# Macaron block: routed experts, self-attention, routed experts over sixteen sequences

A Trainium2 kernel in raw Bass, and a series of changes to it. Each change is traced through the code, then its result is given.

The kernel routes all tokens to eight experts through DRAM, runs attention over 16 batches of 256 tokens, and routes each batch to a second round of experts. Every engine walks `batch(0)` to `batch(17)` through `run`, with the middle twelve in a `Fori`, and on every engine but SyncE each batch has eight pair steps `p`. Batch `b` overlaps the attention of `b`, the output projection and normalisation of `b - 1`, the routing of `b - 2` and the preparation of `b + 1`. The PSUM bank PJ is shared in turn by the kinds "g", "logit", "rank", "o", "o_back", "yT" and "tT", and `take` makes TensorE wait for the previous kind's reader. Semaphore counts order everything else between the engines.

## The inputs

The reference program's inputs, by name, type and shape:

~~~text
L0_attn_x: float32 [16, 256, 128]
L0_attn_w_q: float32 [16, 128, 64]
L0_attn_w_k: float32 [16, 128, 64]
L0_attn_w_v: float32 [16, 128, 64]
L0_attn_w_o: float32 [1024, 128]
L0_ffn_gate_weight: float32 [8, 128]
L0_ffn_ln_gamma: float32 [128]
L0_ffn_ln_beta: float32 [128]
L0_ffn_wi: float32 [8, 128, 512]
L0_ffn_wo: float32 [8, 512, 128]
L0_ffn_conf_w1: float32 [64, 128]
L0_ffn_conf_b1: float32 [64]
L0_ffn_conf_w2: float32 [1, 64]
L0_ffn_conf_b2: float32 [1]
L0_ffn_comp_w: float32 [1, 128]
L0_ffn_comp_b: float32 [1]
~~~

## The kernel

This version passes the check below. Parts that the changes do not touch are left out, as marked.

~~~python
import numpy as np
import concourse.bass as bass
from concourse import mybir
from contextlib import ExitStack
F32 = mybir.dt.float32
F32R = mybir.dt.float32r
BF16 = mybir.dt.bfloat16
I32 = mybir.dt.int32
ALU = mybir.AluOpType
ACT = mybir.ActivationFunctionType
AX = mybir.AxisListType
P = 128
D = 128
NB, SEQ = 16, 256
NT = NB * SEQ // P
NH, DK = 16, 64
NPAIR = NH // 2
NE, FF = 8, 512
CAP = 256
SLOTS = NE * CAP
NI = FF // P
GT = 8
NG = NT // GT
BT = SEQ // P
EPS = 1e-5
SCALE = 1.0 / float(np.sqrt(DK))
NOSLOT = 2 * SLOTS
ROW_RES, ROW_ID, ROW_WT, ROW = D, 2 * D, 2 * D + 1, 2 * D + 2
NOTOK = 2 * NT * P
def macaron_kernel(nc, x, w_qT, w_kT, w_v, w_o, gate, gamma, beta, wi, wo, ident_in, before_in, ebase_in, rev_in,
                   noslot_in, tokid_in, empty_in, out):
    ctx = ExitStack()
    with ctx:
        def sb(name, shape, dt=F32):
            return ctx.enter_context(nc.sbuf_tensor(name, shape, dt))
        def sem(name):
            return ctx.enter_context(nc.semaphore(name))
        X = sb("X", [P, NT, D])
# ... lines 39 to 80 left out
            def __call__(self, name, i):
                return self.tiles[name][i if self.ring > 1 else 0]
# ... lines 83 to 101 left out
        def behind(q, k):
            at0 = NI * CAP + k * BT * D
            return shared[q][:, at0:at0 + BT * D].rearrange("p (t d) -> p t d", d=D)
# ... lines 105 to 111 left out
        V = X[:, 0:16, :].rearrange("p (t c) d -> p t (c d)", t=BT)
# ... lines 113 to 123 left out
        SC = [[ctx.enter_context(nc.psum_tensor(f"SC{i}{c}", [P, 512], F32)) for c in range(2)] for i in range(2)]
        PT = [ctx.enter_context(nc.psum_tensor(f"PT{h}", [P, 512], F32)) for h in range(2)]
        PJ = ctx.enter_context(nc.psum_tensor("PJ", [P, 512], F32))
        Z = ctx.enter_context(nc.psum_tensor("Z", [P, 512], F32))
        disp = [nc.dram_tensor(f"disp{f}", [SLOTS, ROW], F32, kind="Internal").ap() for f in range(2)]
        x1_dram = nc.dram_tensor("x1_dram", [NT * P, D], F32, kind="Internal").ap()
# ... lines 130 to 134 left out
        R = []
# ... lines 136 to 160 left out
        ABANK = [SC[1][0], SC[1][1], PT[0], PT[1]]
        def heads4(t, q):
            return t[:, 8 * (q // 2):8 * (q // 2) + 8, :].rearrange("p (k two) d -> p k two d", two=2)[:, :, q % 2, :]
        def four(bank):
            return bank[:].rearrange("p (k d) -> p k d", k=4)
        def bc(ap, n):
            return ap.unsqueeze(2).to_broadcast([P, ap.shape[1], n])
        N_VAR = 7
        def dve_var(dve, stats, chain_sem, mean, diff, m2, vare, var, base):
# ... lines 170 to 176 left out
            dve.wait_ge(chain_sem, k + 4)
            nc.vector.scalar_tensor_tensor(var, m2, 1.0 / D, diff, ALU.mult, ALU.add).then_inc(chain_sem, 1)
            dve.wait_ge(chain_sem, k + 6)
            nc.vector.tensor_scalar(vare, var, EPS, None, ALU.add).then_inc(chain_sem, 1)
        def is_first(i, n=1):
            return isinstance(i, int) and i < n
        def route_stats(dve, f, i, xs):
            r, s, n = rt[f], R[f], rt[f].n
            for j in range(n):
                ins = nc.vector.bn_stats(r("st", i)[:, j, :], xs[:, j, :])
            ins.then_inc(s["first"], 1)
            dve.wait_ge(s["first"], i + 1)
            b, vars_ = i * (N_VAR + 2), r("vars", i)
            dve_var(dve, r("st", i), s["stats"], r("mean", i)[:], r("diff", i)[:], r("m2", i)[:], vars_[:, 0:n],
                    r("var", i)[:], b)
            dve.wait_ge(s["stats"], b + N_VAR)
            nc.vector.reciprocal(r("rvar", i)[:], vars_[:, 0:n]).then_inc(s["stats"], 1)
            dve.wait_ge(s["stats"], b + N_VAR + 1)
            nc.vector.tensor_tensor(r("ratio", i)[:], r("rvar", i)[:], r("var", i)[:], ALU.mult) \
                .then_inc(s["stats"], 1)
            dve.wait_ge(s["stats"], b + N_VAR + 2)
            nc.vector.tensor_scalar(vars_[:, n:2 * n], r("ratio", i)[:], EPS, None, ALU.add) \
                .then_inc(s["var_ready"], 1)
        def route_rstd(pool, f, i):
            r, s = rt[f], R[f]
            pool.wait_ge(s["var_ready"], i + 1)
            nc.gpsimd.tensor_tensor(r("rstd", i)[:], r("vars", i)[:], mhalf[:, 0:2 * r.n], ALU.pow) \
                .then_inc(s["rstd_ready"], 1)
        def route_norm(dve, f, i, xs, ids):
            r, s, n = rt[f], R[f], rt[f].n
            row = r("row", i)
            mean, rst = r("mean", i), r("rst", i)
            rs, rs2 = r("rstd", i)[:, 0:n], r("rstd", i)[:, n:2 * n]
            amul, cadd = r("amul", i), r("cadd", i)
            dve.wait_ge(s["rstd_ready"], i + 1)
            nc.vector.tensor_tensor(rst[:], rs, rs2, ALU.mult).then_inc(s["norm"], 1)
            nc.vector.tensor_scalar(amul[:], rs, 0.5, 1.0, ALU.mult, ALU.add).then_inc(s["aff"], 1)
            nc.vector.scalar_tensor_tensor(cadd[:], rs, -0.5, mean[:], ALU.mult, ALU.mult).then_inc(s["aff"], 1)
            dve.wait_ge(s["norm"], i + 1)
            if r.ring == 1 and not is_first(i):
                dve.wait_ge(s["scattered"], i * n * 16)
                dve.wait_ge(s["stored"], i * 16)
            for j in range(n):
                ins = nc.vector.tensor_scalar(row[:, j, 0:D], xs[:, j, :], mean[:, j:j + 1], rst[:, j:j + 1],
                                              ALU.subtract, ALU.mult)
            ins.then_inc(s["tok_done"], 1)
            nc.vector.tensor_copy(row[:, :, ROW_ID], ids).then_inc(s["id_set"], 1)
        def read_logits(dve, f, i, logits):
            dve.wait_ge(R[f]["logit_ps"], i + 1)
            nc.vector.tensor_copy(rt[f]("lg", i)[:], logits).then_inc(R[f]["logit_read"], 1)
        def route_pick(dve, f, i):
            r, s, n = rt[f], R[f], rt[f].n
            b = i * 4
            lg, cand, hotf = r("lg", i)[:], r("cand", i)[:], r("hotf", i)[:]
            dve.wait_ge(s["logit_read"], i + 1)
            nc.vector.tensor_reduce(r("lmax", i)[:], lg, AX.X, ALU.max).then_inc(s["hots"], 1)
            dve.wait_ge(s["hots"], b + 1)
            nc.vector.tensor_tensor(r("dlt", i)[:], lg, bc(r("lmax", i)[:], NE), ALU.subtract) \
                .then_inc(s["delta_ready"], 1)
            dve.wait_ge(s["delta_ready"], i + 1)
            nc.vector.scalar_tensor_tensor(cand, r("dlt", i)[:], 0.0, rev[:].unsqueeze(1).to_broadcast([P, n, NE]),
                                           ALU.is_ge, ALU.mult).then_inc(s["hots"], 1)
            dve.wait_ge(s["hots"], b + 2)
            nc.vector.tensor_reduce(r("cmax", i)[:], cand, AX.X, ALU.max).then_inc(s["hots"], 1)
            dve.wait_ge(s["hots"], b + 3)
            nc.vector.tensor_tensor(hotf, cand, bc(r("cmax", i)[:], NE), ALU.is_equal).then_inc(s["hots"], 1)
            dve.wait_ge(s["hots"], b + 4)
            nc.vector.tensor_copy(r("hot", i)[:], hotf).then_inc(s["hot_ready"], 1)
        N_FINAL = 11
        def read_ranks(dve, f, i, ranks):
            r, n = rt[f], rt[f].n
            dve.wait_ge(R[f]["rank_ps"], i + 1)
            nc.vector.tensor_copy(r("rkp", i)[:], ranks[:, 0:n, :])
            nc.vector.tensor_copy(r("tot", i)[:], ranks[:, n, :]).then_inc(R[f]["rank_read"], 1)
        def route_final(dve, f, i):
            r, s, n = rt[f], R[f], rt[f].n
            b = i * N_FINAL
            fin, hotf, row = s["final"], r("hotf", i)[:], r("row", i)
            tt, ts, stt = nc.vector.tensor_tensor, nc.vector.tensor_scalar, nc.vector.scalar_tensor_tensor
            tt(r("bsel", i)[:], hotf, ebase[:].unsqueeze(1).to_broadcast([P, n, NE]), ALU.mult).then_inc(fin, 1)
            dve.wait_ge(s["exl_ready"], i + 1)
            nc.vector.tensor_reduce(r("den", i)[:], r("exl", i)[:], AX.X, ALU.add).then_inc(fin, 1)
            if is_first(i):
                dve.wait_ge(consts, 4)
            else:
                dve.wait_ge(s["seen_done"], i)
            dve.wait_ge(s["rank_read"], i + 1)
            tt(r("rk", i)[:], r("rkp", i)[:], r.seen[:].unsqueeze(1).to_broadcast([P, n, NE]), ALU.add).then_inc(fin, 1)
            dve.wait_ge(fin, b + 3)
            tt(r.seen[:], r("tot", i)[:], r.seen[:], ALU.add).then_inc(s["seen_done"], 1)
            tt(r("rsel", i)[:], r("rk", i)[:], hotf, ALU.mult).then_inc(fin, 1)
            nc.vector.tensor_reduce(r("base", i)[:], r("bsel", i)[:], AX.X, ALU.add).then_inc(fin, 1)
            nc.vector.reciprocal(r("rden", i)[:], r("den", i)[:]).then_inc(fin, 1)
            dve.wait_ge(fin, b + 4)
            nc.vector.tensor_reduce(r("rank", i)[:], r("rsel", i)[:], AX.X, ALU.add).then_inc(fin, 1)
            dve.wait_ge(fin, b + 7)
            ts(r("keep", i)[:], r("rank", i)[:], float(CAP), None, ALU.is_lt).then_inc(fin, 1)
            tt(r("d1", i)[:], r("rank", i)[:], r("base", i)[:], ALU.add).then_inc(fin, 1)
            dve.wait_ge(fin, b + 9)
            tt(r("d2", i)[:], r("d1", i)[:], noslot[:, 0:n], ALU.subtract).then_inc(fin, 1)
            stt(row[:, :, ROW_WT], r("keep", i)[:], 0.5, r("rden", i)[:], ALU.mult, ALU.mult).then_inc(s["id_set"], 1)
            dve.wait_ge(fin, b + 10)
            tt(r("d3", i)[:], r("d2", i)[:], r("keep", i)[:], ALU.mult).then_inc(fin, 1)
            dve.wait_ge(s["id_set"], 2 * i + 2)
            dve.wait_ge(fin, b + 11)
            tt(r("dest", i)[:], r("d3", i)[:], noslot[:, 0:n], ALU.add).then_inc(s["dest_ready"], 1)
        def route_scatter(pool, f, i):
            r, s = rt[f], R[f]
            for j in range(r.n):
                nc.gpsimd.indirect_dma_start(
                    out=disp[f][:, :], out_offset=bass.IndirectOffsetOnAxis(r("dest", i)[:, j:j + 1], 0),
                    in_=r("row", i)[:, j, :], in_offset=None, bounds_check=SLOTS - 1,
                    oob_is_err=False).then_inc(s["scattered"], 16)
# ... lines 290 to 300 left out
        UPS = [[SC[1][0], SC[1][1]], [PT[0], PT[1]]]
        DNS = [PJ, Z]
# ... lines 303 to 359 left out
        def dve_expert_out(dve, E):
# ... lines 361 to 369 left out
            ins.then_inc(eres_ready, 1)
        def pool_expert_out(pool, E, target):
            pool.wait_ge(eid_ready, E + 1)
            pool.wait_ge(eres_ready, E + 1)
            for c in range(2):
                nc.gpsimd.indirect_dma_start(
                    out=target, out_offset=bass.IndirectOffsetOnAxis(eid[E % 2][:, c:c + 1], 0),
                    in_=eres[E % 2][:, c, :], in_offset=None, bounds_check=NT * P - 1,
                    oob_is_err=False).then_inc(eres_out[E % 2], 16)
        def experts(f, take_in, up, down):
            E0 = NE * f
# ... lines 381 to 389 left out
        def sp_experts(sp, f):
            sp.wait_ge(R[f]["scattered"], NT * 16)
            for E in range(NE * f, NE * f + NE):
                sp_rows(sp, E)
# ... lines 394 to 396 left out
        NV = 4 * BT
        VPS = Z[:, SEQ:2 * SEQ]
        HALF = PJ[:, 0:SEQ]
        MIDDLE = {0: ("logit", -2), 2: ("rank", -2), 3: ("o", -1), 4: ("o_back", -1), 5: ("yT", 1), 7: ("tT", -1)}
        PJ_READ = {"g": (g_lo, NPAIR), "rank": (R[1]["rank_read"], 1), "o": (oT_ready, 1), "o_back": (o_added, 1), "yT": (yT_lo, 1),
                   "tT": (R[1]["tT_ready"], 1), "logit": (R[1]["logit_read"], 1)}
        O_TAIL = {0: range(5), 1: (5,), 2: (6,), 3: (7,)}
        def o_bank(b):
            return SC[0][0][:, 0:SEQ] if isinstance(b, int) and b == NB else HALF
        def valid(b):
            return not isinstance(b, int) or 0 <= b < NB
        def at(b, p):
            return b * NPAIR + p
        def run(eng, batch):
            batch(0, 0)
            batch(1, 1)
            with eng.Fori(1, NB // 2 - 1) as k:
                batch(2 * k, 0)
                batch(2 * k + 1, 1)
            batch(NB - 2, 0)
            batch(NB - 1, 1)
            batch(NB, 0)
            batch(NB + 1, 1)
        def seq(b):
            return slice(BT * b, BT * b + BT) if isinstance(b, int) else bass.ds(BT * b, BT)
        def back(b, p, k):
            return (b, p - k) if p >= k else (b - 1, p - k + NPAIR)
        def fwd(b, p):
            return (b, p + 1) if p + 1 < NPAIR else (b + 1, 0)
        @block.sync
        def _(sp):
            for g in range(NG):
                sp.dma_start(X[:, g * GT:(g + 1) * GT, :], xt[:, g * GT:(g + 1) * GT, :]).then_inc(x_in[g], 16)
            def empty_slots(f):
                for q in range(SLOTS // P // 4):
                    sp.dma_start(disp[f][q * 4 * P:(q + 1) * 4 * P, :].rearrange("(r p) d -> p r d", p=P),
                                 empty[:]).then_inc(disp_emptied[f], 16)
# ... lines 434 to 440 left out
            for g in range(NG):
                sp.wait_ge(R[0]["x_done"], g + 1)
                sp.dma_start(x1t[:, g * GT:(g + 1) * GT, :], rt[0]("row", g)[:, :, ROW_RES:ROW_RES + D]) \
                    .then_inc(R[0]["stored"], 16)
# ... lines 445 to 455 left out
            def load_x1(b, par):
                if not is_first(b, 2):
                    sp.wait_ge(x_plus_ya, b - 1)
                sp.dma_start(x1[par][:], x1t[:, seq(b), :]).then_inc(x1_in[par], 16)
            def batch(b, par):
                if valid(b + 2):
                    load_x1(b + 2, par)
                if valid(b - 2):
                    sp.wait_ge(R[1]["x_done"], b - 1)
                    sp.dma_start(ot[:, seq(b - 2), :], rt[1]("row", 0)[:, :, ROW_RES:ROW_RES + D]) \
                        .then_inc(R[1]["stored"], 16)
            load_x1(0, 0)
            load_x1(1, 1)
            run(sp, batch)
            sp_experts(sp, 1)
            for par in range(2):
                sp.wait_ge(eres_out[par], 32 * NE)
            sp.wait_ge(R[1]["stored"], 16 * NB)
        @block.gpsimd
        def _(pool):
            nc.gpsimd.memset(mhalf[:], -0.5).then_inc(consts, 1)
            nc.gpsimd.memset(ones[:], 1.0).then_inc(consts, 1)
            nc.gpsimd.memset(rt[0].seen[:], 0.0).then_inc(consts, 1)
            nc.gpsimd.memset(rt[1].seen[:], 0.0).then_inc(consts, 1)
            pool.wait_ge(consts, 4)
            def scatter(g):
                pool.wait_ge(R[0]["x_done"], g + 1)
                pool.wait_ge(R[0]["dest_ready"], g + 1)
                route_scatter(pool, 0, g)
            for g in range(NG):
                route_rstd(pool, 0, g)
            pool.wait_ge(disp_emptied[0], 16 * (SLOTS // P // 4))
            for g in range(NG):
                scatter(g)
            pool.wait_ge(wv_hi, 1)
            nc.gpsimd.tensor_tensor(wvl[:], wv[:], wvh[:].bitcast(F32), ALU.subtract).then_inc(wv_lo, 1)
            pool.wait_ge(R[0]["stored"], 16 * NG)
            for e in range(NE):
                pool_expert_out(pool, e, x1_dram[:, :])
            pool.wait_ge(disp_emptied[1], 16 * (SLOTS // P // 4))
            def prep_rstd(b):
                pool.wait_ge(c_chain, N_VAR * (b + 1))
                nc.gpsimd.tensor_tensor(c_rs[:], c_vare[:], mhalf[:, 0:BT], ALU.pow).then_inc(c_rstd, 1)
            def batch(b, par):
                for p in range(NPAIR):
                    zb, zp = back(b, p, 4)
                    if valid(zb):
                        pool.wait_ge(z_ready, at(zb, zp) + 1)
                        nc.gpsimd.tensor_tensor(zl[:, zp, :], zf[zp % 2][:], zh[:, zp, :].bitcast(F32),
                                                ALU.subtract).then_inc(z_lo, 1)
                    if p == 6 and valid(b - 1):
                        route_rstd(pool, 1, b - 1)
                    pb, pp = back(b, p, 1)
                    if p == 3 and valid(b - 2):
                        pool.wait_ge(R[1]["x_done"], b - 1)
                        pool.wait_ge(R[1]["dest_ready"], b - 1)
                    if valid(pb):
                        pool.wait_ge(rsum_ready, at(pb, pp) + 1)
                        q = pp % 4
                        v = prob[q][:].rearrange("p c h k -> p (c h) k")
                        nc.gpsimd.tensor_tensor(v, v, bc(rsum[q][:], SEQ), ALU.mult).then_inc(prob_ready, 1)
                    if p == 2 and valid(b + 1):
                        prep_rstd(b + 1)
                    if p == 3 and valid(b - 2):
                        route_scatter(pool, 1, 0)
            prep_rstd(0)
            run(pool, batch)
            pool.wait_ge(R[1]["stored"], 16 * NB)
            for e in range(NE):
                pool_expert_out(pool, NE + e, out.rearrange("b s d -> (b s) d"))
        @block.scalar
        def _(act):
            for tile, source in ((ident, ident_in), (tri_f, before_in), (tokid, tokid_in), (gcol, gamma), (bcol, beta),
                                 (gateT, gate), (rev, rev_in), (ebase, ebase_in), (noslot, noslot_in)):
                act.dma_start(tile[:], source).then_inc(const_in, 16)
            act.dma_start(empty[:], empty_in).then_inc(empty_in_done, 16)
            act.wait_ge(consts, 4)
            def load_exp_table(k):
                if k > 1:
                    act.wait_ge(table_loaded, k - 1)
                nc.scalar.activation(spare[:], mhalf[:, 0:1], ACT.Exp).then_inc(table_loaded, 1)
            load_exp_table(1)
            act.wait_ge(const_in, 144)
            def route_tT(f, i, banks, width):
                r, s = rt[f], R[f]
                for k, bank in enumerate(banks):
                    act.wait_ge(s["tT_ps"], len(banks) * i + k + 1)
                    nc.scalar.activation(r("tokT", i)[:].rearrange("p n q -> p (n q)")[:, k * width:(k + 1) * width],
                                         bank[:, 0:width], ACT.Identity, bias=bcol[:], scale=gcol[:]) \
                        .then_inc(s["tT_ready"], 1)
            def route_exp(f, i):
                r, s = rt[f], R[f]
                act.wait_ge(s["delta_ready"], i + 1)
                nc.scalar.activation(r("exl", i)[:], r("dlt", i)[:], ACT.Exp).then_inc(s["exl_ready"], 1)
            def residual(f, i, xs):
                amul, cadd, row = rt[f]("amul", i), rt[f]("cadd", i), rt[f]("row", i)
                act.wait_ge(R[f]["aff"], 2 * i + 2)
                for j in range(rt[f].n):
                    ins = nc.scalar.activation(row[:, j, ROW_RES:ROW_RES + D], xs[:, j, :], ACT.Identity,
                                               bias=cadd[:, j:j + 1], scale=amul[:, j:j + 1])
                ins.then_inc(R[f]["x_done"], 1)
            for g in range(NG):
                route_tT(0, g, [SC[0][0], SC[0][1]], 512)
                if g:
                    route_exp(0, g - 1)
                residual(0, g, X[:, g * GT:(g + 1) * GT, :])
            route_exp(0, NG - 1)
            act.wait_ge(watt_in, 48)
            nc.scalar.activation(wvh[:], wv[:], ACT.Copy).then_inc(wv_hi, 1)
            for q in range(4):
                act.wait_ge(a_ps, q + 1)
                nc.scalar.activation(heads4(ah, q), four(ABANK[q]), ACT.Copy).then_inc(a_hi, 1)
            for e in range(NE):
                act.wait_ge(ew_in[e], 32)
                nc.scalar.activation(ewi_hi[e][:], ewi[e], ACT.Copy).then_inc(ewi_rounded, 1)
            act.wait_ge(wo_in, 16)
            nc.scalar.activation(woh[:], wos, ACT.Copy).then_inc(wo_hi, 1)
            for E in range(NE):
                act_expert(act, E)
            def prep_hi(b, par):
                act.wait_ge(yT_ps, b + 1)
                nc.scalar.activation(yTh[par][:], HALF, ACT.Copy).then_inc(yT_hi, 1)
            def g_hi_part(b, p):
                act.wait_ge(g_ps, at(b, p) + 1)
                if not (isinstance(b, int) and at(b, p) < 2):
                    act.wait_ge(scores_ps, 2 * at(b, p) - 2)
                nc.scalar.activation(Gh[p % 2][:], PJ[:], ACT.Copy).then_inc(g_hi, 1)
            def exps(p, c):
                for h in range(2):
                    k = 2 * c + h
                    ins = nc.scalar.activation(
                        prob[p % 4][:, c, h, :], SC[p % 2][c][:, h * SEQ:(h + 1) * SEQ], ACT.Exp,
                        bias=nbias[p % 4][:, k:k + 1], scale=SCALE, accum_out=sums[p % 4][:, k:k + 1])
                ins.then_inc(exp_done, 1)
            def batch(b, par):
                for p in range(NPAIR):
                    zb, zp = back(b, p, 4)
                    if valid(zb):
                        act.wait_ge(z_ps, at(zb, zp) + 1)
                        if not is_first(zb):
                            act.wait_ge(o_ps, zb)
                        if not (isinstance(zb, int) and at(zb, zp) < 2):
                            act.wait_ge(z_lo, at(zb, zp) - 1)
                        nc.scalar.activation(zh[:, zp, :], Z[:, 0:SEQ], ACT.Copy)
                        nc.scalar.activation(zf[zp % 2][:], Z[:, 0:SEQ], ACT.Copy).then_inc(z_ready, 1)
                    nb, np_ = fwd(b, p)
                    if valid(nb):
                        g_hi_part(nb, np_)
                    pb, pp = back(b, p, 1)
                    if valid(pb):
                        act.wait_ge(bias_ready, at(pb, pp) + 1)
                        if not (isinstance(pb, int) and at(pb, pp) < 4):
                            act.wait_ge(pT_ps, 2 * at(pb, pp) - 6)
                        exps(pp, 0)
                    if valid(b):
                        act.wait_ge(v_ps, NV * b + p + 1)
                        nc.scalar.activation(V[:, p % BT, (p // BT) * SEQ:(p // BT + 1) * SEQ], VPS,
                                             ACT.Copy).then_inc(v_ready, 1)
                    if valid(pb):
                        exps(pp, 1)
                    if p == 3 and valid(b - 2):
                        residual(1, b - 2, x2)
                    if p == 3 and valid(b - 1):
                        act.wait_ge(o_ps, b)
                        nc.scalar.activation(oT.rearrange("p t d -> p (t d)"), o_bank(b), ACT.Copy) \
                            .then_inc(oT_ready, 1)
                    if p == 5 and valid(b + 1):
                        prep_hi(b + 1, 1 - par)
                    if p == 7 and valid(b - 1):
                        route_tT(1, b - 1, [HALF], SEQ)
                    tb, tp = back(b, p, 2)
                    if valid(tb):
                        act.wait_ge(pT_ps, 2 * at(tb, tp) + 1)
                        if not (isinstance(tb, int) and at(tb, tp) < 2):
                            act.wait_ge(z_ps, at(tb, tp) - 1)
                        nc.scalar.activation(probT[tp % 2][0].rearrange("p j q -> p (j q)"), PT[0][:],
                                             ACT.Copy).then_inc(pT_even, 1)
                    if p == 1 and valid(b - 2):
                        route_exp(1, b - 2)
            load_exp_table(2)
            prep_hi(0, 0)
            g_hi_part(0, 0)
            run(act, batch)
            for E in range(NE, 2 * NE):
                act_expert(act, E)
        @block.vector
        def _(dve):
            logits8 = PJ[:, 0:GT * NE].rearrange("p (n e) -> p n e", e=NE)
            ranks8 = Z[:, 0:(GT + 1) * NE].rearrange("p (n e) -> p n e", e=NE)
            def stats(g):
                dve.wait_ge(x_in[g], 16)
                route_stats(dve, 0, g, X[:, g * GT:(g + 1) * GT, :])
            def norm(g):
                route_norm(dve, 0, g, X[:, g * GT:(g + 1) * GT, :], tokid[:, g * GT:(g + 1) * GT])
            def pick(g):
                read_logits(dve, 0, g, logits8)
                route_pick(dve, 0, g)
            def final(g):
                read_ranks(dve, 0, g, ranks8)
                route_final(dve, 0, g)
# ... lines 656 to 670 left out
            dve.wait_ge(wo_hi, 1)
            nc.vector.tensor_tensor(wol[:], wos, woh[:].bitcast(F32), ALU.subtract).then_inc(wo_lo, 1)
            experts(0, lambda E: dve_expert_in(dve, E), lambda E: None, lambda E: dve_expert_out(dve, E))
            def prep_stats(b, par):
                dve.wait_ge(x1_in[par], 8 * (b - par) + 16)
                for j in range(BT):
                    ins = nc.vector.bn_stats(c_st[:, j, :], x1[par][:, j, :])
                ins.then_inc(c_stats, 1)
                dve.wait_ge(c_stats, b + 1)
                dve_var(dve, c_st, c_chain, c_mean[:], c_diff[:], c_m2[:], c_vare[:], c_var_[:],
                        b * N_VAR)
            def prep_norm(b, par):
                dve.wait_ge(c_rstd, b + 1)
                nc.vector.tensor_scalar(c_mul[:], c_rs[:], 1.0, None, ALU.add).then_inc(c_aff, 1)
                nc.vector.scalar_tensor_tensor(c_add[:], c_rs[:], -1.0, c_mean[:], ALU.mult, ALU.mult) \
                    .then_inc(c_aff, 1)
                if not is_first(b):
                    dve.wait_ge(yT_ps, b)
                for j in range(BT):
                    ins = nc.vector.tensor_scalar(ya[:, j, :], x1[par][:, j, :], c_mean[:, j:j + 1],
                                                  c_rs[:, j:j + 1], ALU.subtract, ALU.mult)
                ins.then_inc(ya_ready, 1)
            def prep_x1y(b, par):
                if not is_first(b, 2):
                    dve.wait_ge(o_added, b - 1)
                dve.wait_ge(c_aff, 2 * b + 2)
                for j in range(BT):
                    ins = nc.vector.tensor_scalar(x1y[par][:, j, :], x1[par][:, j, :], c_mul[:, j:j + 1],
                                                  c_add[:, j:j + 1], ALU.mult, ALU.add)
                ins.then_inc(x_plus_ya, 1)
            def prep_lo(b, par):
                dve.wait_ge(yT_hi, b + 1)
                nc.vector.tensor_tensor(yTl[par][:], HALF, yTh[par][:].bitcast(F32),
                                        ALU.subtract).then_inc(yT_lo, 1)
            def g_lo_part(b, p):
                dve.wait_ge(g_hi, at(b, p) + 1)
                nc.vector.tensor_tensor(Gl[p % 2][:], PJ[:], Gh[p % 2][:].bitcast(F32), ALU.subtract) \
                    .then_inc(g_lo, 1)
            def ranks_from_pj(b):
                read_ranks(dve, 1, b, PJ[:, 0:(BT + 1) * NE].rearrange("p (n e) -> p n e", e=NE))
            def batch(b, par):
                for p in range(NPAIR):
                    nb, np_ = fwd(b, p)
                    if valid(nb):
                        g_lo_part(nb, np_)
                    if valid(b):
                        g = at(b, p)
                        for c in range(2):
                            dve.wait_ge(scores_ps, 2 * g + c + 1)
                            ins = nc.vector.tensor_reduce(
                                mx[p % 4][:, 2 * c:2 * c + 2],
                                SC[p % 2][c][:].rearrange("p (h k) -> p h k", h=2), AX.X, ALU.max)
                        ins.then_inc(max_done, 1)
                        dve.wait_ge(max_done, g + 1)
                        nc.vector.tensor_scalar(nbias[p % 4][:], mx[p % 4][:], -SCALE, None,
                                                ALU.mult).then_inc(bias_ready, 1)
                    pb, pp = back(b, p, 1)
                    if valid(pb):
                        dve.wait_ge(exp_done, 2 * at(pb, pp) + 2)
                        if not (isinstance(pb, int) and at(pb, pp) < 4):
                            dve.wait_ge(prob_ready, at(pb, pp) - 3)
                        nc.vector.reciprocal(rsum[pp % 4][:], sums[pp % 4][:]).then_inc(rsum_ready, 1)
                    if p == 3 and valid(b - 2):
                        route_final(dve, 1, b - 2)
                    if p == 3 and valid(b + 1):
                        prep_norm(b + 1, 1 - par)
                    if p == 2 and valid(b - 2) and valid(b):
                        ranks_from_pj(b - 2)
                    if p == 4 and valid(b - 1):
                        if not is_first(b - 1):
                            dve.wait_ge(R[1]["x_done"], b - 1)
                        dve.wait_ge(o_back_ps, b)
                        nc.vector.tensor_tensor(x2, HALF.rearrange("p (t d) -> p t d", d=D),
                                                x1y[1 - par], ALU.add).then_inc(o_added, 1)
                    if p == 5 and valid(b + 1):
                        prep_lo(b + 1, 1 - par)
                    if p == 0 and valid(b - 2):
                        read_logits(dve, 1, b - 2, PJ[:, 0:BT * NE].rearrange("p (n e) -> p n e", e=NE))
                    tb, tp = back(b, p, 2)
                    if valid(tb):
                        dve.wait_ge(pT_ps, 2 * at(tb, tp) + 2)
                        if not (isinstance(tb, int) and at(tb, tp) < 2):
                            dve.wait_ge(z_ps, at(tb, tp) - 1)
                        nc.vector.tensor_copy(probT[tp % 2][1].rearrange("p j q -> p (j q)"),
                                              PT[1][:]).then_inc(pT_odd, 1)
                    if p == 2 and valid(b - 2) and not valid(b):
                        ranks_from_pj(b - 2)
                    if p == 0 and valid(b - 2):
                        route_pick(dve, 1, b - 2)
                    if p == 1 and valid(b + 1):
                        prep_stats(b + 1, 1 - par)
                    if p == 4 and valid(b + 1):
                        prep_x1y(b + 1, 1 - par)
                    if p == 5 and valid(b - 1):
                        dve.wait_ge(o_added, b)
                        route_stats(dve, 1, b - 1, x2)
                    if p == 6 and valid(b - 1):
                        route_norm(dve, 1, b - 1, x2, tokid[:, seq(b - 1)])
            prep_stats(0, 0)
            prep_norm(0, 0)
            prep_x1y(0, 0)
            prep_lo(0, 0)
            g_lo_part(0, 0)
# ... lines 774 to 776 left out
        def _(pe):
# ... lines 778 to 799 left out
            def ranks(g):
                pe.wait_ge(s["hot_ready"], g + 1)
                if g:
                    pe.wait_ge(s["rank_read"], g)
                pe_ranks(0, g, Z[:, 0:(GT + 1) * NE].rearrange("p (n e) -> p n e", e=NE)).then_inc(s["rank_ps"], 1)
            transposes(0)
            for g in range(NG):
# ... lines 807 to 825 left out
            def take(b, kind, u, db):
                if last[0] is not None:
                    k, lu, ldb = last[0]
                    s, per = PJ_READ[k]
                    pe.wait_ge(s, per * (b + ldb) + lu + 1)
                last[0] = (kind, u, db)
            def pe_yT(b, par):
                pe.wait_ge(ya_ready, b + 1)
                for j in range(BT):
                    ins = nc.tensor.transpose(PJ[:, j * P:(j + 1) * P], ya[:, j, :], ident[:])
                ins.then_inc(yT_ps, 1)
# ... lines 837 to 860 left out
            def pe_v(b, par, p):
                zb, zp = back(b, p, 4)
                if valid(zb):
                    pe.wait_ge(z_ready, at(zb, zp) + 1)
                elif p:
                    pe.wait_ge(v_ready, p)
                part = slice((p // BT) * SEQ, (p // BT + 1) * SEQ)
                t = slice((p % BT) * P, (p % BT + 1) * P)
                nc.tensor.matmul(VPS, yTh[par][:, t], wvh[:, part], start=True, stop=False)
                nc.tensor.matmul(VPS, yTh[par][:, t], wvl[:, part], start=False, stop=False)
                nc.tensor.matmul(VPS, yTl[par][:, t], wvh[:, part], start=False, stop=True).then_inc(v_ps, 1)
            def pe_o(b, pairs):
                o = o_bank(b)
                for k in pairs:
                    nc.tensor.matmul(o, woh[:, k, :], zh[:, k, :], start=k == 0, stop=False)
                    nc.tensor.matmul(o, wol[:, k, :], zh[:, k, :], start=False, stop=False)
                    ins = nc.tensor.matmul(o, woh[:, k, :], zl[:, k, :], start=False, stop=k == NPAIR - 1)
                return ins
            def middle(b, par, p):
                kind, db = MIDDLE[p]
                tb = b + db
                if not valid(tb):
                    return
                if kind == "yT":
                    take(b, kind, 0, db)
                    pe_yT(tb, 1 - par)
                elif kind == "o":
                    if valid(b):
                        pe.wait_ge(z_lo, at(tb, NPAIR - 1) + 1)
                        take(b, kind, 0, db)
                        pe_o(b, range(NPAIR)).then_inc(o_ps, 1)
                elif kind == "o_back":
                    pe.wait_ge(oT_ready, tb + 1)
                    take(b, kind, 0, db)
                    for c in range(BT):
                        ins = nc.tensor.transpose(PJ[:, c * P:(c + 1) * P], oT[:, c, :], ident[:])
                    ins.then_inc(o_back_ps, 1)
                elif kind == "tT":
                    pe.wait_ge(R[1]["tok_done"], tb + 1)
                    take(b, kind, 0, db)
                    for j in range(BT):
                        ins = nc.tensor.transpose(PJ[:, j * P:(j + 1) * P], rt[1]("row", 0)[:, j, 0:D], ident[:])
                    ins.then_inc(R[1]["tT_ps"], 1)
                elif kind == "logit":
                    pe.wait_ge(R[1]["tT_ready"], tb + 1)
                    take(b, kind, 0, db)
                    for j in range(BT):
                        ins = nc.tensor.matmul(PJ[:, j * NE:(j + 1) * NE], rt[1]("tokT", 0)[:, j, :], gateT[:],
                                               start=True, stop=True)
                    ins.then_inc(R[1]["logit_ps"], 1)
                elif kind == "rank":
                    pe.wait_ge(R[1]["hot_ready"], tb + 1)
                    take(b, kind, 0, db)
                    pe_ranks(1, 0, PJ[:, 0:(BT + 1) * NE].rearrange("p (n e) -> p n e", e=NE)) \
                        .then_inc(R[1]["rank_ps"], 1)
            def batch(b, par):
                for p in range(NPAIR):
                    nb, np_ = fwd(b, p)
                    if valid(nb):
                        take(b, "g", np_, 0 if p + 1 < NPAIR else 1)
                        pe_g(nb, np_, par if p + 1 < NPAIR else 1 - par)
                    if valid(b):
                        g = at(b, p)
                        pe.wait_ge(g_lo, g + 1)
                        if not (isinstance(b, int) and g < 2):
                            pe.wait_ge(exp_done, 2 * g - 2)
                        for c in range(2):
                            if c == 1:
                                pe_v(b, par, p)
                            for h in range(2):
                                o = SC[p % 2][c][:, h * SEQ:(h + 1) * SEQ]
                                q = slice(h * SEQ + c * P, h * SEQ + (c + 1) * P)
                                nc.tensor.matmul(o, Gh[p % 2][:, q], yTh[par][:], start=True, stop=False)
                                nc.tensor.matmul(o, Gh[p % 2][:, q], yTl[par][:], start=False, stop=False)
                                ins = nc.tensor.matmul(o, Gl[p % 2][:, q], yTh[par][:], start=False, stop=True)
                            ins.then_inc(scores_ps, 1)
                    pe_transpose_probs(b, p, 0)
                    if p in MIDDLE:
                        middle(b, par, p)
                    pe_transpose_probs(b, p, 1)
                    zb, zp = back(b, p, 3)
                    if valid(zb):
                        g = at(zb, zp)
                        pe.wait_ge(pT_even, g + 1)
                        pe.wait_ge(pT_odd, g + 1)
                        pe.wait_ge(v_ready, NV * zb + BT * (zp // 2 + 1))
                        if not valid(b) and zp + zb:
                            pe.wait_ge(z_ready, g)
                        if valid(b):
                            pe.wait_ge(v_ready, NV * b + p + 1)
                        for j in range(2):
                            for h in range(2):
                                ins = nc.tensor.matmul(
                                    Z[DK * h:DK * h + DK, 0:SEQ], V[:, j, (2 * zp + h) * DK:(2 * zp + h + 1) * DK],
                                    probT[zp % 2][h][:, j, :], start=j == 0, stop=j == 1)
                        ins.then_inc(z_ps, 1)
                    if valid(b - 1) and not valid(b) and p in O_TAIL:
                        pe.wait_ge(exp_done, 2 * NB * NPAIR)
                        pe.wait_ge(z_lo, at(NB - 1, O_TAIL[p][-1]) + 1)
                        ins = pe_o(b, O_TAIL[p])
                        if p == 3:
                            ins.then_inc(o_ps, 1)
                k, u, db = last[0]
                last[0] = (k, u, db - 1)
            take(0, "yT", 0, 0)
            pe_yT(0, 0)
            take(0, "g", 0, 0)
            pe_g(0, 0, 0)
            run(pe, batch)
            pe.wait_ge(R[1]["rank_read"], NB)
            experts(1, lambda E: pe_expert_in(pe, E), lambda E: pe_expert_up(pe, E), lambda E: pe_expert_down(pe, E))
_INS = ["x", "w_qT", "w_kT", "w_v", "w_o", "gate", "gamma", "beta", "wi", "wo", "ident", "before", "ebase", "rev",
        "noslot", "tokid", "empty"]
def kernel(**inputs):
# ... lines 975 to 978 left out
    data = {
# ... lines 980 to 991 left out
        "ebase": np.tile(np.arange(NE, dtype=np.float32) * CAP, (P, 1)),
        "rev": np.tile(np.arange(NE, 0, -1, dtype=np.float32), (P, 1)),
# ... lines 994 to 1000 left out
    for name in _INS:
        v = np.ascontiguousarray(data[name])
        arrays[f"in_{name}_dram"] = v
        args.append(nc.dram_tensor(f"in_{name}_dram", v.shape, mybir.dt.from_np(v.dtype), kind="ExternalInput").ap())
    out = nc.dram_tensor("out_0_dram", (NB, SEQ, D), F32, kind="ExternalOutput").ap()
# ... lines 1006 to 1009 left out
~~~

## The check

Each version is built for the chip and then run in the instruction-level simulator with its race detector on. The run must end, and the outputs must be finite and agree with the reference within bounds. A version can fail by a data race (a PSUM bank conflict among them), a semaphore race, a deadlock, NaN or inf, wrong values, a read of memory that it has not written, or a refusal by the build. The simulator fills memory that was never written with NaN and refuses most reads of bytes that still belong to an earlier tile.

## Change 1, to the kernel above

~~~diff
--- before.py
+++ after.py
@@ -869,13 +869,6 @@
                 nc.tensor.matmul(VPS, yTh[par][:, t], wvh[:, part], start=True, stop=False)
                 nc.tensor.matmul(VPS, yTh[par][:, t], wvl[:, part], start=False, stop=False)
                 nc.tensor.matmul(VPS, yTl[par][:, t], wvh[:, part], start=False, stop=True).then_inc(v_ps, 1)
-            def pe_o(b, pairs):
-                o = o_bank(b)
-                for k in pairs:
-                    nc.tensor.matmul(o, woh[:, k, :], zh[:, k, :], start=k == 0, stop=False)
-                    nc.tensor.matmul(o, wol[:, k, :], zh[:, k, :], start=False, stop=False)
-                    ins = nc.tensor.matmul(o, woh[:, k, :], zl[:, k, :], start=False, stop=k == NPAIR - 1)
-                return ins
             def middle(b, par, p):
                 kind, db = MIDDLE[p]
                 tb = b + db
@@ -885,10 +878,13 @@
                     take(b, kind, 0, db)
                     pe_yT(tb, 1 - par)
                 elif kind == "o":
-                    if valid(b):
-                        pe.wait_ge(z_lo, at(tb, NPAIR - 1) + 1)
-                        take(b, kind, 0, db)
-                        pe_o(b, range(NPAIR)).then_inc(o_ps, 1)
+                    pe.wait_ge(z_lo, at(tb, NPAIR - 1) + 1)
+                    take(b, kind, 0, db)
+                    for k in range(NPAIR):
+                        nc.tensor.matmul(HALF, woh[:, k, :], zh[:, k, :], start=k == 0, stop=False)
+                        nc.tensor.matmul(HALF, wol[:, k, :], zh[:, k, :], start=False, stop=False)
+                        ins = nc.tensor.matmul(HALF, woh[:, k, :], zl[:, k, :], start=False, stop=k == NPAIR - 1)
+                    ins.then_inc(o_ps, 1)
                 elif kind == "o_back":
                     pe.wait_ge(oT_ready, tb + 1)
                     take(b, kind, 0, db)
@@ -954,12 +950,6 @@
                                     Z[DK * h:DK * h + DK, 0:SEQ], V[:, j, (2 * zp + h) * DK:(2 * zp + h + 1) * DK],
                                     probT[zp % 2][h][:, j, :], start=j == 0, stop=j == 1)
                         ins.then_inc(z_ps, 1)
-                    if valid(b - 1) and not valid(b) and p in O_TAIL:
-                        pe.wait_ge(exp_done, 2 * NB * NPAIR)
-                        pe.wait_ge(z_lo, at(NB - 1, O_TAIL[p][-1]) + 1)
-                        ins = pe_o(b, O_TAIL[p])
-                        if p == 3:
-                            ins.then_inc(o_ps, 1)
                 k, u, db = last[0]
                 last[0] = (k, u, db - 1)
             take(0, "yT", 0, 0)
~~~

The change removes `pe_o` and the `O_TAIL` matmuls, so `middle` issues the "o" matmuls for every valid batch, the last included, into `HALF`. Two things are to be checked: whether the bank that `o_bank(b)` gives ScalarE's copy into `oT` is the one those matmuls wrote for every `b`, and whether at `b == NB` the waits on `z_lo` and in `take` can be met before PJ is overwritten.

After the diff every "o" group, at `b == 16` too, runs `nc.tensor.matmul(HALF, woh[:, k, :], zh[:, k, :], start=k == 0, stop=False)` and its two companions, so all 16 batches leave their projection in PJ. ScalarE still copies `o_bank(b)`, which is `SC[0][0][:, 0:SEQ]` when `b` is the integer 16. The last printed write there is the score matmul of pair 6 of batch 15, with `c` and `h` at 0. For batches 0 to 14 both sides name PJ; for batch 15 they do not.

At `b == 16` the matmuls wait for `z_lo` at 128, which GpSimd reaches at `p == 3` from ScalarE's `z_ready`. `take` waits for `rank_read` at 16 - 2 + 1 = 15, which `ranks_from_pj(14)` gives at `p == 2`. Both waits are met, and `o_ps` reaches 16.

That count releases the copy, which puts raw attention scores into `oT`. "o_back" transposes them, the add puts them into `x2`, and the projection in PJ is overwritten unread. Batch 15 comes out wrong.

Verdict: it gives wrong values.

Result: the version gave wrong values.

~~~text
output 0 (16, 256, 128): relative error 9.195e-01 (under 2e-2 is asked for); farthest at (15, 57, 69): 42.771358489990234 for -2.8626110553741455
~~~

## Change 2, to the kernel above

~~~diff
--- before.py
+++ after.py
@@ -617,8 +617,7 @@
                         residual(1, b - 2, x2)
                     if p == 3 and valid(b - 1):
                         act.wait_ge(o_ps, b)
-                        nc.scalar.activation(oT.rearrange("p t d -> p (t d)"), o_bank(b), ACT.Copy) \
-                            .then_inc(oT_ready, 1)
+                        nc.scalar.activation(oT.rearrange("p t d -> p (t d)"), HALF, ACT.Copy).then_inc(oT_ready, 1)
                     if p == 5 and valid(b + 1):
                         prep_hi(b + 1, 1 - par)
                     if p == 7 and valid(b - 1):
~~~

The change makes ScalarE's copy into `oT` read `HALF` for every batch, where it read the bank that `o_bank(b)` returned. Two things are to be checked: whether the bank that `pe_o` writes for each batch is the one that the copy then reads, and whether the wait on `o_ps` keeps the copy of `HALF` clear of other engines' accesses to PJ at `b == NB`.

`pe_o` writes `o = o_bank(b)`. For `b` from 1 to 15 that is `HALF`, as in the copy. At `b == 16` the `O_TAIL` matmuls write `SC[0][0][:, 0:SEQ]`, while the copy now reads PJ, which no "o" matmul of batch 15 wrote. Batch 15 would get wrong numbers, but values are compared only after the run has ended.

At `b == 16`, `p == 2`, VectorE's `ranks_from_pj(14)` reads PJ and raises `rank_read` to 15. `middle` skips "o" there, so no `take` waits for that count before the sixteenth `o_ps`. The tail at `p == 3` waits for `exp_done` and for `z_lo` at 128. That count leads back through `z_ready` and `z_ps` to `pT_odd` at 128, raised by the `probT` copy at `p == 1`, and `ranks_from_pj(14)` stands behind that copy in VectorE's queue. ScalarE's other waits, `aff` at 30 among them, reach no further.

So ScalarE's read of PJ is unordered against VectorE's. The Trainium skill's PSUM page counts two engines reading one bank and quadrant together as a collision, and this is met during the run.

Verdict: it fails with a data race.

Result: the version failed with a data race.

~~~text
PsumBankConflict: PSUM bank conflict (core 0): Activation READ(PJ) and the earlier DVE READ(PJ) both use PSUM bank 6, partitions 0-31, and nothing orders them: the earlier instruction is DVE instruction #1914 and engine Activation is only synchronized with DVE instructions through #1912. Two engines may not access one 2048-byte PSUM bank within the same 32-partition quadrant at the same time, reads included and whether or not their bytes overlap (here partitions 0-127 on DVE and 0-127 on Activation): the bank is one single-ported RAM per partition and the hardware does not arbitrate. On trn2 the NEFF runs to completion and NRT reports TRAINIUM_NC_ERROR_TYPE_PSUM_COLLISION (NRT_EXEC_COMPLETED_WITH_ERR, code 1004), a colliding read can return corrupted data and a colliding Activation or DVE write is mostly dropped; measured for every pairing of a PE write, an Activation read or write and a DVE read or write in one block, clean across quadrants and across banks. Order the two with a semaphore wait, or put them on different banks. (neuron-cc's scheduler fences such pairs, in a pass concourse does not run; Tile serializes the accesses to each PSUM bank.)
[cut]
~~~

## Change 3, to the kernel above

~~~diff
--- before.py
+++ after.py
@@ -400,9 +400,6 @@
         MIDDLE = {0: ("logit", -2), 2: ("rank", -2), 3: ("o", -1), 4: ("o_back", -1), 5: ("yT", 1), 7: ("tT", -1)}
         PJ_READ = {"g": (g_lo, NPAIR), "rank": (R[1]["rank_read"], 1), "o": (oT_ready, 1), "o_back": (o_added, 1), "yT": (yT_lo, 1),
                    "tT": (R[1]["tT_ready"], 1), "logit": (R[1]["logit_read"], 1)}
-        O_TAIL = {0: range(5), 1: (5,), 2: (6,), 3: (7,)}
-        def o_bank(b):
-            return SC[0][0][:, 0:SEQ] if isinstance(b, int) and b == NB else HALF
         def valid(b):
             return not isinstance(b, int) or 0 <= b < NB
         def at(b, p):
@@ -617,8 +614,7 @@
                         residual(1, b - 2, x2)
                     if p == 3 and valid(b - 1):
                         act.wait_ge(o_ps, b)
-                        nc.scalar.activation(oT.rearrange("p t d -> p (t d)"), o_bank(b), ACT.Copy) \
-                            .then_inc(oT_ready, 1)
+                        nc.scalar.activation(oT.rearrange("p t d -> p (t d)"), HALF, ACT.Copy).then_inc(oT_ready, 1)
                     if p == 5 and valid(b + 1):
                         prep_hi(b + 1, 1 - par)
                     if p == 7 and valid(b - 1):
@@ -706,8 +702,6 @@
                 dve.wait_ge(g_hi, at(b, p) + 1)
                 nc.vector.tensor_tensor(Gl[p % 2][:], PJ[:], Gh[p % 2][:].bitcast(F32), ALU.subtract) \
                     .then_inc(g_lo, 1)
-            def ranks_from_pj(b):
-                read_ranks(dve, 1, b, PJ[:, 0:(BT + 1) * NE].rearrange("p (n e) -> p n e", e=NE))
             def batch(b, par):
                 for p in range(NPAIR):
                     nb, np_ = fwd(b, p)
@@ -734,8 +728,8 @@
                         route_final(dve, 1, b - 2)
                     if p == 3 and valid(b + 1):
                         prep_norm(b + 1, 1 - par)
-                    if p == 2 and valid(b - 2) and valid(b):
-                        ranks_from_pj(b - 2)
+                    if p == 2 and valid(b - 2):
+                        read_ranks(dve, 1, b - 2, PJ[:, 0:(BT + 1) * NE].rearrange("p (n e) -> p n e", e=NE))
                     if p == 4 and valid(b - 1):
                         if not is_first(b - 1):
                             dve.wait_ge(R[1]["x_done"], b - 1)
@@ -753,8 +747,6 @@
                             dve.wait_ge(z_ps, at(tb, tp) - 1)
                         nc.vector.tensor_copy(probT[tp % 2][1].rearrange("p j q -> p (j q)"),
                                               PT[1][:]).then_inc(pT_odd, 1)
-                    if p == 2 and valid(b - 2) and not valid(b):
-                        ranks_from_pj(b - 2)
                     if p == 0 and valid(b - 2):
                         route_pick(dve, 1, b - 2)
                     if p == 1 and valid(b + 1):
@@ -869,13 +861,6 @@
                 nc.tensor.matmul(VPS, yTh[par][:, t], wvh[:, part], start=True, stop=False)
                 nc.tensor.matmul(VPS, yTh[par][:, t], wvl[:, part], start=False, stop=False)
                 nc.tensor.matmul(VPS, yTl[par][:, t], wvh[:, part], start=False, stop=True).then_inc(v_ps, 1)
-            def pe_o(b, pairs):
-                o = o_bank(b)
-                for k in pairs:
-                    nc.tensor.matmul(o, woh[:, k, :], zh[:, k, :], start=k == 0, stop=False)
-                    nc.tensor.matmul(o, wol[:, k, :], zh[:, k, :], start=False, stop=False)
-                    ins = nc.tensor.matmul(o, woh[:, k, :], zl[:, k, :], start=False, stop=k == NPAIR - 1)
-                return ins
             def middle(b, par, p):
                 kind, db = MIDDLE[p]
                 tb = b + db
@@ -885,10 +870,13 @@
                     take(b, kind, 0, db)
                     pe_yT(tb, 1 - par)
                 elif kind == "o":
-                    if valid(b):
-                        pe.wait_ge(z_lo, at(tb, NPAIR - 1) + 1)
-                        take(b, kind, 0, db)
-                        pe_o(b, range(NPAIR)).then_inc(o_ps, 1)
+                    pe.wait_ge(z_lo, at(tb, NPAIR - 1) + 1)
+                    take(b, kind, 0, db)
+                    for k in range(NPAIR):
+                        nc.tensor.matmul(HALF, woh[:, k, :], zh[:, k, :], start=k == 0, stop=False)
+                        nc.tensor.matmul(HALF, wol[:, k, :], zh[:, k, :], start=False, stop=False)
+                        ins = nc.tensor.matmul(HALF, woh[:, k, :], zl[:, k, :], start=False, stop=k == NPAIR - 1)
+                    ins.then_inc(o_ps, 1)
                 elif kind == "o_back":
                     pe.wait_ge(oT_ready, tb + 1)
                     take(b, kind, 0, db)
@@ -954,12 +942,6 @@
                                     Z[DK * h:DK * h + DK, 0:SEQ], V[:, j, (2 * zp + h) * DK:(2 * zp + h + 1) * DK],
                                     probT[zp % 2][h][:, j, :], start=j == 0, stop=j == 1)
                         ins.then_inc(z_ps, 1)
-                    if valid(b - 1) and not valid(b) and p in O_TAIL:
-                        pe.wait_ge(exp_done, 2 * NB * NPAIR)
-                        pe.wait_ge(z_lo, at(NB - 1, O_TAIL[p][-1]) + 1)
-                        ins = pe_o(b, O_TAIL[p])
-                        if p == 3:
-                            ins.then_inc(o_ps, 1)
                 k, u, db = last[0]
                 last[0] = (k, u, db - 1)
             take(0, "yT", 0, 0)
~~~

The change drops `O_TAIL`, `o_bank` and `pe_o`, puts every batch's "o" matmuls and their `oT` copy on `HALF`, and gives `read_ranks` one place at `p == 2`. Two things are to be checked: whether the "o" matmuls and the `oT` copy agree on bank and order at `b == NB`, and whether VectorE can wait on `rank_ps` before its `probT` copy without a cycle of waits.

At `b == 16`, `p == 3`, the "o" matmuls write `HALF` and ScalarE's copy reads `HALF` after `act.wait_ge(o_ps, b)`. Before the matmuls, `take` finds "rank" as the last kind and waits for `rank_read` at 16 - 2 + 1 = 15, raised when VectorE has read PJ. The wait for `z_lo` at 128 needs the z matmul of pair 7, which TensorE issues at `p == 2`, then ScalarE's first work and GpSimd's first work at `p == 3`. None of these waits for `o_ps` at 16. VectorE's next read of PJ is behind `o_back_ps` at 16, and "o_back" needs `oT_ready` at 16. Bank and order agree.

At `p == 2`, `read_ranks` needs the rank matmuls. Their own waits on VectorE are `hot_ready`, raised at `p == 0`, and the one in `take`: `g_lo`, raised at the head of `p == 2`, or from `b == 16` `logit_read`, raised at `p == 0`. TensorE issues `middle` before `pe_transpose_probs(b, p, 1)`, and VectorE reads ranks before it waits for the odd `probT`, so the two queues run the same way. For `b` of 16 and 17, `back(b, 2, 2)` is `(b, 0)`, invalid, and no `probT` copy stands there.

Verdict: it passes the check.

Result: the version passed the check.

## Change 4, on top of change 3

~~~diff
--- before.py
+++ after.py
@@ -457,9 +457,9 @@
             def batch(b, par):
                 if valid(b + 2):
                     load_x1(b + 2, par)
-                if valid(b - 2):
-                    sp.wait_ge(R[1]["x_done"], b - 1)
-                    sp.dma_start(ot[:, seq(b - 2), :], rt[1]("row", 0)[:, :, ROW_RES:ROW_RES + D]) \
+                if valid(b - 1):
+                    sp.wait_ge(R[1]["x_done"], b)
+                    sp.dma_start(ot[:, seq(b - 1), :], rt[1]("row", 0)[:, :, ROW_RES:ROW_RES + D]) \
                         .then_inc(R[1]["stored"], 16)
             load_x1(0, 0)
             load_x1(1, 1)
~~~

The change makes the sync engine's `batch(b)` store the residual rows of batch `b - 1`, waiting for `x_done` to reach `b`, instead of those of batch `b - 2`. Two things are to be checked: whether each `x_done` count can be reached without a `load_x1` queued behind that wait, and whether every batch is stored once, before `route_norm` overwrites `row`.

SyncE's `batch(b)` issues `load_x1(b + 2, par)` and then waits for `x_done` at `b`. ScalarE raises that count with the residual of batch `b - 1`, in its batch `b + 1` at `p == 3`. Up to there VectorE uses `x1` of batch `b + 2`, in `prep_stats` at `p == 1`, and that load is ahead of the wait. The first load behind it, of batch `b + 3`, is read in VectorE's batch `b + 2`. `load_x1(b + 2, par)` itself needs `x_plus_ya` at `b + 1`, raised in VectorE's batch `b - 1`. No circle closes.

`valid(b - 1)` holds for `b` from 1 to 16, so 16 stores give 256, the final `sp.wait_ge(R[1]["stored"], 16 * NB)`. For batch `i`, `route_norm` waits for `stored` at `i * 16` at `p == 6` of batch `i + 1`; the store of `i - 1` was released at `p == 3` of that batch. ScalarE's residual of batch `i` waits only for `aff`, but it follows `route_tT` of `i` on ScalarE, whose `tT_ps` follows `tok_done` at `i + 1`, raised after that wait. Each row is stored before it is overwritten.

Verdict: it passes the check.

Result: the version passed the check.

## Change 5, on top of change 4

~~~diff
--- before.py
+++ after.py
@@ -221,6 +221,13 @@
                                               ALU.subtract, ALU.mult)
             ins.then_inc(s["tok_done"], 1)
             nc.vector.tensor_copy(row[:, :, ROW_ID], ids).then_inc(s["id_set"], 1)
+            if f == 0:
+                return
+            dve.wait_ge(s["aff"], 2 * i + 2)
+            for j in range(n):
+                ins = nc.vector.tensor_scalar(row[:, j, ROW_RES:ROW_RES + D], xs[:, j, :], amul[:, j:j + 1],
+                                              cadd[:, j:j + 1], ALU.mult, ALU.add)
+            ins.then_inc(s["x_done"], 1)
         def read_logits(dve, f, i, logits):
             dve.wait_ge(R[f]["logit_ps"], i + 1)
             nc.vector.tensor_copy(rt[f]("lg", i)[:], logits).then_inc(R[f]["logit_read"], 1)
@@ -500,11 +507,8 @@
                         pool.wait_ge(z_ready, at(zb, zp) + 1)
                         nc.gpsimd.tensor_tensor(zl[:, zp, :], zf[zp % 2][:], zh[:, zp, :].bitcast(F32),
                                                 ALU.subtract).then_inc(z_lo, 1)
-                    if p == 6 and valid(b - 1):
-                        route_rstd(pool, 1, b - 1)
                     pb, pp = back(b, p, 1)
                     if p == 3 and valid(b - 2):
-                        pool.wait_ge(R[1]["x_done"], b - 1)
                         pool.wait_ge(R[1]["dest_ready"], b - 1)
                     if valid(pb):
                         pool.wait_ge(rsum_ready, at(pb, pp) + 1)
@@ -515,6 +519,8 @@
                         prep_rstd(b + 1)
                     if p == 3 and valid(b - 2):
                         route_scatter(pool, 1, 0)
+                    if p == 5 and valid(b - 1):
+                        route_rstd(pool, 1, b - 1)
             prep_rstd(0)
             run(pool, batch)
             pool.wait_ge(R[1]["stored"], 16 * NB)
@@ -527,11 +533,6 @@
                 act.dma_start(tile[:], source).then_inc(const_in, 16)
             act.dma_start(empty[:], empty_in).then_inc(empty_in_done, 16)
             act.wait_ge(consts, 4)
-            def load_exp_table(k):
-                if k > 1:
-                    act.wait_ge(table_loaded, k - 1)
-                nc.scalar.activation(spare[:], mhalf[:, 0:1], ACT.Exp).then_inc(table_loaded, 1)
-            load_exp_table(1)
             act.wait_ge(const_in, 144)
             def route_tT(f, i, banks, width):
                 r, s = rt[f], R[f]
@@ -544,18 +545,18 @@
                 r, s = rt[f], R[f]
                 act.wait_ge(s["delta_ready"], i + 1)
                 nc.scalar.activation(r("exl", i)[:], r("dlt", i)[:], ACT.Exp).then_inc(s["exl_ready"], 1)
-            def residual(f, i, xs):
-                amul, cadd, row = rt[f]("amul", i), rt[f]("cadd", i), rt[f]("row", i)
-                act.wait_ge(R[f]["aff"], 2 * i + 2)
-                for j in range(rt[f].n):
-                    ins = nc.scalar.activation(row[:, j, ROW_RES:ROW_RES + D], xs[:, j, :], ACT.Identity,
+            def residual(g):
+                amul, cadd, row = rt[0]("amul", g), rt[0]("cadd", g), rt[0]("row", g)
+                act.wait_ge(R[0]["aff"], 2 * g + 2)
+                for j in range(GT):
+                    ins = nc.scalar.activation(row[:, j, ROW_RES:ROW_RES + D], X[:, g * GT + j, :], ACT.Identity,
                                                bias=cadd[:, j:j + 1], scale=amul[:, j:j + 1])
-                ins.then_inc(R[f]["x_done"], 1)
+                ins.then_inc(R[0]["x_done"], 1)
             for g in range(NG):
                 route_tT(0, g, [SC[0][0], SC[0][1]], 512)
                 if g:
                     route_exp(0, g - 1)
-                residual(0, g, X[:, g * GT:(g + 1) * GT, :])
+                residual(g)
             route_exp(0, NG - 1)
             act.wait_ge(watt_in, 48)
             nc.scalar.activation(wvh[:], wv[:], ACT.Copy).then_inc(wv_hi, 1)
@@ -610,8 +611,6 @@
                                              ACT.Copy).then_inc(v_ready, 1)
                     if valid(pb):
                         exps(pp, 1)
-                    if p == 3 and valid(b - 2):
-                        residual(1, b - 2, x2)
                     if p == 3 and valid(b - 1):
                         act.wait_ge(o_ps, b)
                         nc.scalar.activation(oT.rearrange("p t d -> p (t d)"), HALF, ACT.Copy).then_inc(oT_ready, 1)
@@ -628,7 +627,6 @@
                                              ACT.Copy).then_inc(pT_even, 1)
                     if p == 1 and valid(b - 2):
                         route_exp(1, b - 2)
-            load_exp_table(2)
             prep_hi(0, 0)
             g_hi_part(0, 0)
             run(act, batch)
@@ -687,8 +685,6 @@
                                                   c_rs[:, j:j + 1], ALU.subtract, ALU.mult)
                 ins.then_inc(ya_ready, 1)
             def prep_x1y(b, par):
-                if not is_first(b, 2):
-                    dve.wait_ge(o_added, b - 1)
                 dve.wait_ge(c_aff, 2 * b + 2)
                 for j in range(BT):
                     ins = nc.vector.tensor_scalar(x1y[par][:, j, :], x1[par][:, j, :], c_mul[:, j:j + 1],
@@ -731,8 +727,6 @@
                     if p == 2 and valid(b - 2):
                         read_ranks(dve, 1, b - 2, PJ[:, 0:(BT + 1) * NE].rearrange("p (n e) -> p n e", e=NE))
                     if p == 4 and valid(b - 1):
-                        if not is_first(b - 1):
-                            dve.wait_ge(R[1]["x_done"], b - 1)
                         dve.wait_ge(o_back_ps, b)
                         nc.vector.tensor_tensor(x2, HALF.rearrange("p (t d) -> p t d", d=D),
                                                 x1y[1 - par], ALU.add).then_inc(o_added, 1)
@@ -751,11 +745,11 @@
                         route_pick(dve, 1, b - 2)
                     if p == 1 and valid(b + 1):
                         prep_stats(b + 1, 1 - par)
-                    if p == 4 and valid(b + 1):
-                        prep_x1y(b + 1, 1 - par)
-                    if p == 5 and valid(b - 1):
+                    if p == 4 and valid(b - 1):
                         dve.wait_ge(o_added, b)
                         route_stats(dve, 1, b - 1, x2)
+                    if p == 5 and valid(b + 1):
+                        prep_x1y(b + 1, 1 - par)
                     if p == 6 and valid(b - 1):
                         route_norm(dve, 1, b - 1, x2, tokid[:, seq(b - 1)])
             prep_stats(0, 0)
~~~

The change moves the second router's residual from ScalarE into `route_norm` on VectorE, shifts `route_stats`, `route_rstd` and `prep_x1y`, and drops the exp preloads and several `x_done` and `o_added` waits. Two things are to be checked: whether the remaining order protects `x2` and `x1y` from overwrite before their last read, and whether `dest_ready` alone guarantees complete `row` contents for `route_scatter`.

The add at `p == 4` of batch `b` writes `x2`. Its readers are `route_stats`, behind `dve.wait_ge(o_added, b)`, and `route_norm` at `p == 6`. All run on VectorE, a strict FIFO queue, and the next add comes in batch `b + 1`, after `route_pick` has waited on `hots` from a reduction queued behind these reads. The add also reads `x1y[1 - par]`, which holds batch `b - 1`. `prep_x1y(b + 1, 1 - par)` refills that buffer at `p == 5`, after VectorE has waited for `o_added` at `b`. Between them `var_ready` at `p == 4` feeds `route_rstd` at `p == 5`, which feeds `route_norm`. Both buffers are read out before they are overwritten.

For `route_scatter` of batch `b - 2`, `route_norm` in batch `b - 1` writes the tokens, `ROW_ID` and the residual columns, and `route_final` writes `ROW_WT`. The `dest` instruction waits for `id_set` at `2 * i + 2`, which counts `ROW_ID` and `ROW_WT`. The residual writes stand earlier in the same queue with many instructions between. The Trainium skill's VectorE page reports that one intervening instruction or a semaphore wait is enough for an earlier write on this engine to be seen, and here both stand between: `route_pick` waits on `hots` from a reduction queued behind the residual. `dest_ready` at `b - 1` therefore covers the whole row.

Verdict: it passes the check.

Result: the version passed the check.

## Change 6, on top of change 3

~~~diff
--- before.py
+++ after.py
@@ -221,6 +221,13 @@
                                               ALU.subtract, ALU.mult)
             ins.then_inc(s["tok_done"], 1)
             nc.vector.tensor_copy(row[:, :, ROW_ID], ids).then_inc(s["id_set"], 1)
+            if f == 0:
+                return
+            dve.wait_ge(s["aff"], 2 * i + 2)
+            for j in range(n):
+                ins = nc.vector.tensor_scalar(row[:, j, ROW_RES:ROW_RES + D], xs[:, j, :], amul[:, j:j + 1],
+                                              cadd[:, j:j + 1], ALU.mult, ALU.add)
+            ins.then_inc(s["x_done"], 1)
         def read_logits(dve, f, i, logits):
             dve.wait_ge(R[f]["logit_ps"], i + 1)
             nc.vector.tensor_copy(rt[f]("lg", i)[:], logits).then_inc(R[f]["logit_read"], 1)
@@ -544,18 +551,18 @@
                 r, s = rt[f], R[f]
                 act.wait_ge(s["delta_ready"], i + 1)
                 nc.scalar.activation(r("exl", i)[:], r("dlt", i)[:], ACT.Exp).then_inc(s["exl_ready"], 1)
-            def residual(f, i, xs):
-                amul, cadd, row = rt[f]("amul", i), rt[f]("cadd", i), rt[f]("row", i)
-                act.wait_ge(R[f]["aff"], 2 * i + 2)
-                for j in range(rt[f].n):
-                    ins = nc.scalar.activation(row[:, j, ROW_RES:ROW_RES + D], xs[:, j, :], ACT.Identity,
+            def residual(g):
+                amul, cadd, row = rt[0]("amul", g), rt[0]("cadd", g), rt[0]("row", g)
+                act.wait_ge(R[0]["aff"], 2 * g + 2)
+                for j in range(GT):
+                    ins = nc.scalar.activation(row[:, j, ROW_RES:ROW_RES + D], X[:, g * GT + j, :], ACT.Identity,
                                                bias=cadd[:, j:j + 1], scale=amul[:, j:j + 1])
-                ins.then_inc(R[f]["x_done"], 1)
+                ins.then_inc(R[0]["x_done"], 1)
             for g in range(NG):
                 route_tT(0, g, [SC[0][0], SC[0][1]], 512)
                 if g:
                     route_exp(0, g - 1)
-                residual(0, g, X[:, g * GT:(g + 1) * GT, :])
+                residual(g)
             route_exp(0, NG - 1)
             act.wait_ge(watt_in, 48)
             nc.scalar.activation(wvh[:], wv[:], ACT.Copy).then_inc(wv_hi, 1)
@@ -610,8 +617,6 @@
                                              ACT.Copy).then_inc(v_ready, 1)
                     if valid(pb):
                         exps(pp, 1)
-                    if p == 3 and valid(b - 2):
-                        residual(1, b - 2, x2)
                     if p == 3 and valid(b - 1):
                         act.wait_ge(o_ps, b)
                         nc.scalar.activation(oT.rearrange("p t d -> p (t d)"), HALF, ACT.Copy).then_inc(oT_ready, 1)
@@ -702,6 +707,8 @@
                 dve.wait_ge(g_hi, at(b, p) + 1)
                 nc.vector.tensor_tensor(Gl[p % 2][:], PJ[:], Gh[p % 2][:].bitcast(F32), ALU.subtract) \
                     .then_inc(g_lo, 1)
+            def ranks_from_pj(b):
+                read_ranks(dve, 1, b, PJ[:, 0:(BT + 1) * NE].rearrange("p (n e) -> p n e", e=NE))
             def batch(b, par):
                 for p in range(NPAIR):
                     nb, np_ = fwd(b, p)
@@ -728,8 +735,8 @@
                         route_final(dve, 1, b - 2)
                     if p == 3 and valid(b + 1):
                         prep_norm(b + 1, 1 - par)
-                    if p == 2 and valid(b - 2):
-                        read_ranks(dve, 1, b - 2, PJ[:, 0:(BT + 1) * NE].rearrange("p (n e) -> p n e", e=NE))
+                    if p == 2 and valid(b - 2) and valid(b):
+                        ranks_from_pj(b - 2)
                     if p == 4 and valid(b - 1):
                         if not is_first(b - 1):
                             dve.wait_ge(R[1]["x_done"], b - 1)
@@ -747,6 +754,8 @@
                             dve.wait_ge(z_ps, at(tb, tp) - 1)
                         nc.vector.tensor_copy(probT[tp % 2][1].rearrange("p j q -> p (j q)"),
                                               PT[1][:]).then_inc(pT_odd, 1)
+                    if p == 2 and valid(b - 2) and not valid(b):
+                        ranks_from_pj(b - 2)
                     if p == 0 and valid(b - 2):
                         route_pick(dve, 1, b - 2)
                     if p == 1 and valid(b + 1):
~~~

The change moves the second router's residual from ScalarE into `route_norm` on VectorE and again splits `read_ranks` by `valid(b)` through `ranks_from_pj`. Two things are to be checked: whether every `x_done` wait, VectorE's own before writing `x2` included, is met by an increment earlier in the order, and whether the later `ranks_from_pj` at `b >= NB` reads PJ before `take` lets TensorE overwrite it.

`route_norm(dve, 1, b - 1, x2, tokid[:, seq(b - 1)])` at `p == 6` of batch `b` now raises `x_done` to `b`, for `b` from 1 to 16. Three waits in batch `b` ask for `b - 1`: SyncE's store, GpSimd's at `p == 3`, and VectorE's own at `p == 4`. All are served from VectorE's batch `b - 1`, and VectorE's wait stands behind that increment in its own queue. `route_norm` itself needs `rstd_ready` at `b`, from GpSimd's `p == 6` after `route_stats` at `p == 5`. It also needs `scattered` at 32(b - 1), from GpSimd's `p == 3`, and `stored` at 16(b - 1), whose store needs `x_done` at `b - 1`. Each comes earlier.

For `b` of 16 and 17 the second `ranks_from_pj(b - 2)` applies. `back(b, 2, 2)` is `(b, 0)`, invalid, so no `probT` wait stands before it. At 16 the next kind is "o", and `take` waits for `rank_read` at 15, which this read raises. At 17 "o" and "o_back" name batch 16 and return; TensorE next waits in `pe.wait_ge(R[1]["rank_read"], NB)`. PJ is read before it is rewritten.

Verdict: it passes the check.

Result: the version passed the check.
